# A change to a kernel

A Trainium2 kernel in raw Bass. Each change is traced through the code before it is run; then its result is given, and at the end why.

## The inputs

From the reference program:

~~~python
kernel_name = 'mk_gnn_ffn_d4_gnn_r16_bab3b4'
~~~

The reference program's inputs, by name, type and shape:

~~~text
x: float32 [625, 512]
src: int32 [20000]
dst: int32 [20000]
edge_attr_4: float32 [20000, 4]
edge_attr_8: float32 [20000, 8]
L0_gnn_W1: float32 [512, 512]
L0_gnn_b1: float32 [512]
L0_gnn_W2: float32 [512, 512]
L0_gnn_b2: float32 [512]
L0_ffn_Ws: float32 [512, 8]
L0_ffn_bs: float32 [8]
L0_ffn_W1: float32 [8, 512, 128]
L0_ffn_b1: float32 [8, 128]
L0_ffn_W2: float32 [8, 128, 512]
L0_ffn_b2: float32 [8, 512]
L1_gnn_W_up0: float32 [128, 128]
L1_gnn_W_up1: float32 [128, 128]
L1_gnn_W_mlp1: float32 [8, 64]
L1_gnn_W_mlp2: float32 [64, 64]
L1_gnn_W_mlp3: float32 [64, 64]
L1_gnn_W_mlp4: float32 [64, 512]
L1_gnn_W_out0: float32 [256, 128]
L1_gnn_W_out1: float32 [256, 128]
L1_ffn_W1: float32 [128, 512]
L1_ffn_b1: float32 [128]
L1_ffn_W2: float32 [128, 128]
L1_ffn_b2: float32 [128]
L1_ffn_W3: float32 [512, 128]
L1_ffn_b3: float32 [512]
L2_gnn_W: float32 [512, 1024]
L2_gnn_b: float32 [512]
L2_ffn_W_ih: float32 [4, 2048, 512]
L2_ffn_W_hh: float32 [4, 2048, 512]
L2_ffn_b_ih: float32 [4, 2048]
L2_ffn_b_hh: float32 [4, 2048]
L2_ffn_W_sel: float32 [4, 1536]
L2_ffn_b_sel: float32 [4]
L3_gnn_W_l: float32 [512, 512]
L3_gnn_b_l: float32 [512]
L3_gnn_W_r: float32 [512, 512]
L3_gnn_gamma: float32 [512]
L3_gnn_beta: float32 [512]
L3_ffn_w_q: float32 [512, 512]
L3_ffn_keys: float32 [8, 256, 2, 32]
L3_ffn_weight_down_embed: float32 [4096, 512]
L3_ffn_weight_up_embed: float32 [4096, 512]
~~~

## The kernel

This version passes the check below. Parts that the changes do not touch are left out, as marked.

~~~python
from contextlib import ExitStack
import numpy as np
import concourse.bass as bass
from concourse import mybir
F32 = mybir.dt.float32
F16 = mybir.dt.float16
BF16 = mybir.dt.bfloat16
I32 = mybir.dt.int32
U32 = mybir.dt.uint32
ALU = mybir.AluOpType
ACT = mybir.ActivationFunctionType
X_AXIS = mybir.AxisListType.X
ds = bass.ds
N = 625
D = 512
NT, TN = 5, 125
KC = D // 128
# ... lines 18 to 40 left out
def new_semaphore(nc, name):
    sem = nc.alloc_semaphore(name)
    LIVE.append(sem)
    return sem
# ... lines 45 to 50 left out
    def link(ins):
        count[0] += 1
        ins.then_inc(sem, 1)
        eng.wait_ge(sem, count[0])
# ... lines 55 to 59 left out
        def _(sp):
            for dst, src in pairs:
                sp.dma_start(dst, src).then_inc(loaded, 16)
            sp.wait_ge(loaded, 16 * len(pairs))
# ... lines 64 to 67 left out
        def _(sp):
            for dst, src in pairs:
                sp.dma_start(dst, src).then_inc(loaded, 16)
# ... lines 71 to 75 left out
        def _(sp):
            sp.wait_ge(loaded, total)
    LIVE.append(loaded)
def stage_constants(nc, x_in, x, ident, ones, iota):
    loaded = new_semaphore(nc, "x_loaded")
    made = new_semaphore(nc, "constants_made")
    with nc.Block() as block:
        @block.sync
        def _(sp):
            sp.dma_start(x[:], x_in.rearrange("(i p) d -> p i d", p=TN)).then_inc(loaded, 16)
            sp.wait_ge(loaded, 16)
# ... lines 87 to 95 left out
def stage_graph(nc, src_in, dst_in, dst_rows_in, iota, ident, ones, src_i, dst_f, adj, count, dis, rcount, bounds, more):
    RING = UT
    SETS = 3
    with ExitStack() as ctx:
        def sb(name, shape, dt):
            return ctx.enter_context(nc.sbuf_tensor(name, shape, dt))
# ... lines 102 to 130 left out
        step = new_semaphore(nc, "graph_dve_step")
# ... lines 132 to 146 left out
                def _(g):
                    nc.gpsimd.iota(unit_i[:], pattern=[[1, 1]], base=0, channel_multiplier=1).then_inc(unit_made, 1)
# ... lines 149 to 246 left out
def stage_layernorm(nc, tag, ident, x, xn, xt=None, chunk=None, tiles=NT):
    chunk = chunk or (lambda c: slice(c * 128, (c + 1) * 128))
    with ExitStack() as ctx:
# ... lines 250 to 255 left out
        ps = [ctx.enter_context(nc.psum_tensor(f"{tag}_ps{b}", [128, BANK], F32)) for b in range(2)]
        step = new_semaphore(nc, tag + "_step")
# ... lines 258 to 262 left out
        with nc.Block() as block:
            @block.vector
            def _(v):
                link = linker(v, step)
                for i in range(tiles):
                    last = nc.vector.bn_stats(stats[:, i, :], x[:, i, :])
                link(last)
                for i in range(tiles):
                    last = nc.vector.bn_aggr(mv[:, i, :], stats[:, i, :])
# ... lines 272 to 279 left out
            def _(a):
                a.wait_ge(var_ready, 1)
                nc.scalar.activation(root[:], var[:], ACT.Sqrt).then_inc(rooted, 1)
                if xt is not None:
                    for i in range(tiles):
                        a.wait_ge(turned, i + 1)
                        nc.scalar.copy(xt[:, :, i * TN:(i + 1) * TN], ps[i % 2][:, 0:KC * TN].rearrange("p (c n) -> p c n", c=KC)).then_inc(moved, 1)
# ... lines 287 to 296 left out
def stage_aggregate(nc, tag, src, adj, out_t):
    with ExitStack() as ctx:
        ps = [ctx.enter_context(nc.psum_tensor(f"{tag}_ps{b}", [128, BANK], F32)) for b in range(4)]
        summed = new_semaphore(nc, tag + "_summed")
# ... lines 301 to 304 left out
            def _(pe):
                for k, (c, at, n) in enumerate(jobs):
                    if k >= 4:
                        pe.wait_ge(moved, k - 3)
                    for s in range(NT):
                        m = nc.tensor.matmul(ps[k % 4][:, 0:n], src[:, s, c * 128:(c + 1) * 128], adj[:, s, at:at + n], start=(s == 0), stop=(s == NT - 1))
                    m.then_inc(summed, 1)
            @block.scalar
            def _(a):
                for k, (c, at, n) in enumerate(jobs):
                    a.wait_ge(summed, k + 1)
                    nc.scalar.copy(out_t[:, c, at:at + n], ps[k % 4][:, 0:n]).then_inc(moved, 1)
# ... lines 317 to 320 left out
        def _(v):
            for i in range(NT):
                nc.vector.tensor_scalar(out[:, i, :], x[:, i, :], col[:, i:i + 1], None, ALU.mult).then_inc(done, 1)
            v.wait_ge(done, NT)
def stage_gcn_project(nc, tag, z_t, w, bias, dis, out, x):
    with ExitStack() as ctx:
        tmp = [ctx.enter_context(nc.sbuf_tensor(f"{tag}_tmp{b}", [TN, D], F32)) for b in range(2)]
        ps = [ctx.enter_context(nc.psum_tensor(f"{tag}_ps{b}", [128, BANK], F32)) for b in range(2)]
        ready = new_semaphore(nc, tag + "_ready")
# ... lines 330 to 333 left out
            def _(pe):
                for i in range(NT):
                    if i >= 2:
                        pe.wait_ge(read, i - 1)
                    for c in range(KC):
                        m = nc.tensor.matmul(ps[i % 2][0:TN, :], z_t[:, c, i * TN:(i + 1) * TN], w[:, c, :], start=(c == 0), stop=(c == KC - 1))
                    m.then_inc(ready, 1)
# ... lines 341 to 353 left out
def weights_gcn(sb, w1_in, b1_in, w2_in, b2_in):
    w1, w2 = sb("gcn_w1", [128, KC, D]), sb("gcn_w2", [128, KC, D])
    b1, b2 = sb("gcn_b1", [TN, D]), sb("gcn_b2", [TN, D])
    return (w1, b1, w2, b2), [(w1[:], w1_in.rearrange("(c k) n -> k c n", k=128)), (w2[:], w2_in.rearrange("(c k) n -> k c n", k=128)),
                              (b1[:], rows(b1_in, TN)), (b2[:], rows(b2_in, TN))]
def layer_gcn(nc, x, ident, adj, dis, w1, b1, w2, b2):
    with ExitStack() as ctx:
        def sb(name, shape):
            return ctx.enter_context(nc.sbuf_tensor(name, shape, F32))
        xn, h, z_t = sb("gcn_xn", [TN, NT, D]), sb("gcn_h", [TN, NT, D]), sb("gcn_zt", [128, KC, N])
# ... lines 364 to 369 left out
def weights_experts(sb, ws_in, bs_in, w1_in, b1_in, w2_in, b2_in):
    ws, bs = sb("moe_ws", [128, KC, EXPERTS]), sb("moe_bs", [TN, EXPERTS])
    w1, b1 = sb("moe_w1", [128, EXPERTS, KC, EXPERT_F]), sb("moe_b1", [128, EXPERTS])
    w2, b2 = sb("moe_w2", [128, EXPERTS, D]), sb("moe_b2", [EXPERTS, D])
# ... lines 374 to 376 left out
def layer_experts(nc, x, ident, ones, ws, bs, w1, b1, w2, b2):
    with ExitStack() as ctx:
        def sb(name, shape, dt=F32):
            return ctx.enter_context(nc.sbuf_tensor(name, shape, dt))
        xn, xt = sb("moe_xn", [TN, NT, D]), sb("moe_xt", [128, KC, N])
        lg, mx = sb("moe_logits", [TN, NT, EXPERTS]), sb("moe_max", [TN, NT, 8])
        at, atf = sb("moe_at", [TN, NT, 8], U32), sb("moe_atf", [TN, NT])
# ... lines 384 to 392 left out
        S = {k: new_semaphore(nc, "moe_" + k) for k in ("step", "no_made", "lg_ready", "neg_ready", "exp_ready", "h_raw", "h_ready", "y_ready", "y_used", "g_turned", "g_moved")}
        with nc.Block() as block:
            @block.gpsimd
            def _(g):
                nc.gpsimd.iota(no_i[:], pattern=[[1, EXPERTS]], base=0, channel_multiplier=0).then_inc(S["no_made"], 1)
# ... lines 398 to 429 left out
            def _(a):
                a.wait_ge(S["neg_ready"], 1)
                for i in range(NT):
                    last = nc.scalar.activation(ex[:, i, :], lg[:, i, :], ACT.Exp, bias=neg[:, i:i + 1], accum_out=total[:, i:i + 1])
# ... lines 434 to 471 left out
def stage_edge_mlp(nc, feats_in, w1_in, w2_in, w3_in, h3_dram):
    CH = 500
    ROUNDS = E // CH // 4
    with ExitStack() as ctx:
        def sb(name, shape, dt=F32):
            return ctx.enter_context(nc.sbuf_tensor(name, shape, dt))
# ... lines 478 to 481 left out
        ps = [[ctx.enter_context(nc.psum_tensor(f"mlp_ps{b}{l}", [128, BANK], F32)) for l in range(3)] for b in range(2)]
# ... lines 483 to 485 left out
            def _(v):
                for w in (w1, w2, w3):
                    nc.vector.memset(w[:], 0.0).then_inc(cleared, 1)
                nc.vector.memset(warm[:], 0.0).then_inc(cleared, 1)
                v.wait_ge(cleared, 4)
# ... lines 491 to 496 left out
        seen = new_semaphore(nc, "mlp_seen")
# ... lines 498 to 509 left out
            def _(g):
                with g.Fori(0, ROUNDS) as i:
                    for b in range(2):
                        g.wait_ge(acted[b], i * 3 + 1)
                        for half in range(2):
                            g.dma_start(f[b][half * RADIAL:(half + 1) * RADIAL, :], feats_in[:, ds(i * (4 * CH) + (2 * b + half) * CH, CH)]).then_inc(fed[b], 16)
# ... lines 516 to 537 left out
def stage_up(nc, xt, up, up0_in, up1_in, up_dram):
    with ExitStack() as ctx:
        w0 = ctx.enter_context(nc.sbuf_tensor("up_w0", [MUL, MUL], F32))
        w1 = ctx.enter_context(nc.sbuf_tensor("up_w1", [MUL, MUL], F32))
        ps = [ctx.enter_context(nc.psum_tensor(f"up_ps{b}", [128, BANK], F32)) for b in range(NT)]
        load_all(nc, "up", [(w0[:], up0_in), (w1[:], up1_in)])
        ready, moved, stored = (new_semaphore(nc, "up_" + k) for k in ("ready", "moved", "stored"))
        with nc.Block() as block:
            @block.tensor
            def _(pe):
                for i in range(NT):
                    for c in range(4):
                        m = nc.tensor.matmul(ps[i][0:TN, c * MUL:(c + 1) * MUL], xt[:, c, i * TN:(i + 1) * TN], (w0 if c == 0 else w1)[:], start=True, stop=True, skip_group_check=True)
                    m.then_inc(ready, 1)
            @block.vector
            def _(v):
                for i in range(NT):
                    v.wait_ge(ready, i + 1)
                    nc.vector.tensor_scalar(up[:, i, :], ps[i][0:TN, :], MUL ** -0.5, None, ALU.mult).then_inc(moved, 1)
            @block.sync
            def _(sp):
                sp.wait_ge(moved, NT)
                sp.dma_start(up_dram.rearrange("(i p) d -> p i d", p=TN), up).then_inc(stored, 16)
                sp.wait_ge(stored, 16)
def stage_jobs(nc, iota, bounds, table, first_table, first_count):
    ROW0 = NT
    with ExitStack() as ctx:
        def sb(name, shape, dt=F32):
            return ctx.enter_context(nc.sbuf_tensor("jobs_" + name, shape, dt))
# ... lines 567 to 569 left out
        step = new_semaphore(nc, "jobs_step")
# ... lines 571 to 647 left out
def add_messages(nc, v, S, msg, acc, i, offset):
    v.wait_ge(S["acc"], i + 1)
    for b in range(2):
        part = msg[:, ds(offset + b * BANK, BANK)]
        last = nc.vector.tensor_tensor(part, acc[b][0:TN, :], part, ALU.add)
# ... lines 653 to 658 left out
        g.sem_inc(S["seen"], 1)
# ... lines 660 to 662 left out
    S = {k: new_semaphore(nc, f"{tag}_{k}") for k in ("tpw", "hot", "dot", "ws0", "out", "vec", "acc", "added", "idx", "seen", "cleared", "h3_in", "ready", "summed")}
    return S, [new_semaphore(nc, f"{tag}_snd_in{a}") for a in range(UT)]
def stage_first_messages(nc, up_dram, h3_dram, B, first_table, first_count, msg):
    S, snd_in = message_semaphores(nc, "fm")
    with ExitStack() as ctx:
        ps_w = [ctx.enter_context(nc.psum_tensor(f"fm_psw{a}", [128, BANK], F32)) for a in range(UT)]
        acc = [ctx.enter_context(nc.psum_tensor(f"fm_acc{a}", [128, BANK], F32)) for a in range(2)]
# ... lines 670 to 673 left out
            def _(sp):
                with sp.Fori(0, bound(sp)) as i:
                    tile = table_load(sp, first_table, 0, i, ET - UT)
                    sp.wait_ge(S["tpw"], i * UT + UT)
                    sp.dma_start(B["h3"][0:HIDDEN, :], h3_dram[:, ds(tile * TE, UNIT)]).then_inc(S["h3_in"], 16)
            @block.gpsimd
            def _(g):
                with g.Fori(0, bound(g)) as i:
                    load_edges(nc, g, S, snd_in, B, up_dram, i, table_load(g, first_table, 0, i, ET - UT))
# ... lines 683 to 709 left out
def stage_message_out(nc, tag, msg, wo0_in, wo1_in, ident, x, out, tiles):
    with ExitStack() as ctx:
        w0 = ctx.enter_context(nc.sbuf_tensor(tag + "_w0", [128, 2, MUL], F32))
        w1 = ctx.enter_context(nc.sbuf_tensor(tag + "_w1", [128, 2, MUL], F32))
        mt = [ctx.enter_context(nc.sbuf_tensor(f"{tag}_mt{b}", [128, 8, TN], F32)) for b in range(2)]
        ps_t = [ctx.enter_context(nc.psum_tensor(f"{tag}_pst{b}", [128, BANK], F32)) for b in range(4)]
        ps_o = [ctx.enter_context(nc.psum_tensor(f"{tag}_pso{b}", [128, BANK], F32)) for b in range(2)]
        load_all(nc, tag, [(w0[:], wo0_in.rearrange("(c k) n -> k c n", k=128)), (w1[:], wo1_in.rearrange("(c k) n -> k c n", k=128))])
        turned, moved, ready, used = (new_semaphore(nc, f"{tag}_{k}") for k in ("turned", "moved", "ready", "used"))
        scale = (2 * MUL) ** -0.5 / 10.0
        with nc.Block() as block:
# ... lines 721 to 738 left out
            def _(a):
                for i, t in enumerate(tiles):
                    if i >= 2:
                        a.wait_ge(ready, i - 1)
                    for b in range(2):
                        k = 2 * i + b
                        a.wait_ge(turned, k + 1)
                        nc.scalar.copy(mt[i % 2][:, 4 * b:4 * b + 4, :], ps_t[k % 4][:, 0:4 * TN].rearrange("p (c n) -> p c n", c=4)).then_inc(moved, 1)
            @block.vector
            def _(v):
                for i, t in enumerate(tiles):
                    v.wait_ge(ready, i + 1)
                    nc.vector.scalar_tensor_tensor(out[:, i, 0:MUL], ps_o[i % 2][0:TN, 0:MUL], scale, x[:, i, 0:MUL], ALU.mult, ALU.add)
                    vec = lambda rows: rows[:, i, MUL:D].rearrange("p (u m) -> p m u", m=3)
                    nc.vector.scalar_tensor_tensor(vec(out), ps_o[i % 2][0:TN, MUL:D].rearrange("p (m u) -> p m u", m=3), scale, vec(x), ALU.mult, ALU.add).then_inc(used, 1)
def layer_tensor_product(nc, x, x_first, ident, src_in, dst_in, bounds, whh, msg, attrs_in, feats_in, up0_in, up1_in, w1_in, w2_in, w3_in, w4_in,
                         wo0_in, wo1_in, up_dram, h3_dram):
    at = [0]
    def spare(parts, cols, dt=F32):
        lo, at[0] = at[0], at[0] + 2 * cols
        return whh[0:parts, lo:lo + 2 * cols].bitcast(dt)
    B = {"y": spare(TE, ET * 4), "y3": spare(TE, ET * 4), "w4": spare(128, D), "iota": spare(128, GROUPS * TN), "src_i": spare(TE, ET, I32), "dst_f": spare(TE, ET),
         "h3": spare(128, UNIT)}
    for k, cols, dt in (("idx", 1, I32), ("snd", D, F32), ("hot", TN, F32), ("ws0", MUL, F32), ("dot", MUL, F32), ("m", 1024, F32)):
        B[k] = [spare(TE, cols, dt) for a in range(UT)]
    table = spare(1, 3 * (SHADOW + 1), I32).rearrange("p (k n) -> p k n", k=3)
    stage_edge_mlp(nc, feats_in, w1_in, w2_in, w3_in, h3_dram)
    with ExitStack() as ctx:
        def sb(name, shape, dt=F32):
            return ctx.enter_context(nc.sbuf_tensor(name, shape, dt))
        xn = spare(TN, NT * D).rearrange("p (t d) -> p t d", t=NT)
        xt = spare(128, 4 * N).rearrange("p (c n) -> p c n", c=4)
        up = spare(TN, NT * D).rearrange("p (t d) -> p t d", t=NT)
        first_table, first_count = sb("first_jobs", [1, 3, FIRST_JOBS], I32), sb("first_count", [1, 1], I32)
        numbers, dst_i = spare(128, GROUPS * TN, I32), spare(TE, ET, I32)
        load_all(nc, "tp", [(B["y"], attrs_in), (B["w4"][0:HIDDEN, :], w4_in), (B["src_i"], src_in), (dst_i, dst_in)])
        stage_layernorm(nc, "tp_ln", ident, x, xn, xt, lambda c: slice(0, MUL) if c == 0 else slice(MUL + c - 1, D, 3))
        stage_up(nc, xt, up, up0_in, up1_in, up_dram)
        step, numbered, padded = (new_semaphore(nc, "tp_" + k) for k in ("step", "numbered", "padded"))
        with nc.Block() as block:
            @block.vector
            def _(v):
                link = linker(v, step)
                link(nc.vector.tensor_scalar(B["y"], B["y"], SILU_2MOM / HIDDEN ** 0.5, None, ALU.mult))
                link(nc.vector.tensor_scalar(B["y3"], B["y"], 3.0 ** -0.5, None, ALU.mult))
                link(nc.vector.tensor_copy(B["dst_f"], dst_i))
                v.wait_ge(numbered, 1)
                link(nc.vector.tensor_copy(B["iota"], numbers))
            @block.gpsimd
            def _(g):
                nc.gpsimd.memset(B["w4"][HIDDEN:128, :], 0.0).then_inc(padded, 1)
                nc.gpsimd.memset(B["h3"][HIDDEN:128, :], 0.0).then_inc(padded, 1)
                g.wait_ge(padded, 2)
                nc.gpsimd.iota(numbers, pattern=[[1, GROUPS * TN]], base=0, channel_multiplier=0).then_inc(numbered, 1)
# ... lines 793 to 796 left out
def layer_ode(nc, x, x_first, ident, ones, B, src_msg, w1t_in, b1_in, w2t_in, b2_in, b2_row_in, w3_in, w3t_in, b3_in, b3_row_in, whh_in, whh):
    up_dram, h3_dram, table, msg, wo0_in, wo1_in = src_msg
    STEPS = N - 1
    DT = 1.0 / STEPS
    UN = 4
    CHUNK = GATES // 2
    with ExitStack() as ctx:
        def sb(name, shape, dt=F32):
            return ctx.enter_context(nc.sbuf_tensor(name, shape, dt))
        def spare(lo, cols):
            return whh[:, lo:lo + 2 * cols].bitcast(F32)
        top = CELLS * CELL_COLS - 2 * 2560
# ... lines 809 to 815 stand in the diff
        b3_wide = spare(top + 2 * 1536, KC * 96).rearrange("p (c n) -> p c n", c=KC)
        b2_parts, m0_parts = (sb("ode_" + k, [128, 128], BF16) for k in ("b2_parts", "m0_parts"))
        part16 = sb("ode_part16", [96, 128], BF16)
        ones16 = sb("ode_ones16", [128, 1], BF16)
        a_col = sb("ode_a", [128, 1])
        warm = sb("ode_warm", [128, 1])
        busy_w, busy_x = sb("ode_busy_w", [128, 128], F16), sb("ode_busy_x", [128, 512], F16)
        b_col = [sb(f"ode_b_{q}", [128, 4]) for q in range(UN)]
# ... lines 824 to 841 stand in the diff
        with nc.Block() as block:
# ... lines 843 to 850 stand in the diff
                    m = nc.tensor.matmul(ps_a[:, 0:128], w3[:, c, :], w1t[:, c, :], start=(c == 0), stop=(c == KC - 1))
                m.then_inc(S["ps"], 1)
                for c in range(KC):
                    nc.tensor.matmul(ps_u[:, 0:1], w1t[:, c, :], b3[:, c:c + 1], start=(c == 0), stop=(c == KC - 1))
                for c in range(KC):
                    m = nc.tensor.matmul(ps_z[:, 0:1], w1t[:, c, :], xt[:, c, 0:1], start=(c == 0), stop=(c == KC - 1))
                m.then_inc(S["ps"], 1)
                pe.wait_ge(S["b3_wide"], KC)
                for c in range(KC):
                    m = nc.tensor.matmul(ps_o[0][0:96, 0:128], b3_wide[:, c, :], w1t[:, c, :], start=(c == 0), stop=(c == KC - 1))
                m.then_inc(S["ps"], 1)
            @block.vector
            def _(v):
                link = linker(v, S["step"])
# ... lines 865 to 868 left out
                        link(nc.vector.tensor_copy(parts[p:p + 1, :], part16[p:p + 1, :]))
                        link(nc.vector.tensor_tensor(wide[:], wide[:], part16[:], ALU.subtract))
                link(nc.vector.memset(b3_wide, 0.0))
                for c in range(KC):
                    nc.vector.tensor_scalar(b3_wide[:, c, :], b3_wide[:, c, :], b3[:, c:c + 1], None, ALU.add).then_inc(S["b3_wide"], 1)
                split_rows(b2_wide, b2_parts)
# ... lines 875 to 893 stand in the diff
            return m
        def busy(cols, rounds=BUSY):
            for _ in range(rounds):
                for j in range(4):
                    nc.tensor.matmul(ps_busy[32 * j:32 * j + 32, 0:cols], busy_w[:, 32 * j:32 * j + 32], busy_x[:, 0:cols], start=True, stop=True, skip_group_check=True)
# ... lines 899 to 947 left out
        def steps_tensor(pe, i, fill, gap):
            for r in range(UN):
                k = i * (4 * UN) + 4 * r
                b = b_col[r]
                for s in range(4):
                    fill(6 * r + (0, 2, 3, 4)[s], BUSY_A)
                    pe.wait_ge(S["a"], k + (s + 1))
                    quarters(ps_a, w2t, a_col[:], False, True).then_inc(S["wa"], 1)
                    if s == 0:
                        pe.wait_ge(S["zb"], i * (2 * UN) + (2 * r + 1))
                        quarters(ps_u, ident, zh[:], True, False)
                        fill(6 * r + 1, BUSY_B)
                    elif s == 1:
                        quarters(ps_u, ident, zh[:], True, False)
                        pe.wait_ge(S["zb"], i * (2 * UN) + (2 * r + 2))
# ... lines 963 to 973 left out
                    if s < 3:
                        quarters(ps_u, mt_full if s == 2 else mt_half, b[:, s:s + 1], False, True).then_inc(S["wu"], 1)
                    else:
                        quarters(ps_z, mt_sixth, b[:, 3:4], False, True).then_inc(S["wz"], 1)
                    quarters(ps_a, b2_parts, ones16[:], True, False)
        def steps_scalar(a, i):
            for r in range(UN):
                for s in range(4):
                    if s == 0:
                        a.wait_ge(S["wz"], i * UN + (r + 1))
                        nc.scalar.activation(a_col[:], ps_z[:, 0:1], ACT.Tanh).then_inc(S["a"], 1)
                        nc.scalar.activation(zh[:], ps_z[:, 0:1], ACT.Identity, bias=m0h[:]).then_inc(S["zb"], 1)
                        a.wait_ge(S["out"], i * UN + (r + 1))
                    else:
                        a.wait_ge(S["wu"], i * (3 * UN) + (3 * r + s))
                        nc.scalar.activation(a_col[:], ps_u[:, 0:1], ACT.Tanh).then_inc(S["a"], 1)
                    a.wait_ge(S["wa"], i * (4 * UN) + (4 * r + s + 1))
                    nc.scalar.activation(b_col[r][:, s:s + 1], ps_a[:, 0:1], ACT.Tanh).then_inc(S["b"], 1)
                    if s == 0:
                        nc.scalar.activation(zf[:], ps_z[:, 0:1], ACT.Identity, bias=m0f[:]).then_inc(S["zb"], 1)
        def step_sum(v, i, r):
# ... lines 995 to 1000 left out
            nc.vector.tensor_tensor(sums[:, ds(i * UN + (r + 1), 1)], psum_b[:], b[:, 3:4], ALU.add).then_inc(S["out"], 1)
        with nc.Block() as block:
            @block.sync
            def _(sp):
                with sp.Fori(0, SHADOW + 1) as i:
                    tile = table_load(sp, table, 0, i, ET - UT)
                    sp.wait_ge(M["tpw"], i * UT + UT)
                    sp.dma_start(B["h3"][0:HIDDEN, :], h3_dram[:, ds(tile * TE, UNIT)]).then_inc(M["h3_in"], 16)
            @block.gpsimd
            def _(g):
                with g.Fori(0, SHADOW) as i:
                    load_edges(nc, g, M, snd_in, B, up_dram, i, table_load(g, table, 0, i, ET - UT))
            @block.tensor
            def _(pe):
# ... lines 1015 to 1017 left out
                quarters(ps_z, ident, z0[:], True, True).then_inc(S["wz"], 1)
                quarters(ps_a, b2_parts, ones16[:], True, False)
# ... lines 1020 to 1027 left out
            def _(a):
                nc.scalar.activation(warm[:], b2[:], ACT.Tanh)
                with a.Fori(0, SHADOW) as i:
                    steps_scalar(a, i)
# ... lines 1032 to 1051 left out
        with nc.Block() as block:
            @block.tensor
            def _(pe):
                with pe.Fori(SHADOW, STEPS // UN) as i:
                    steps_tensor(pe, i, lambda n, cols: busy(cols) if n else None, lambda r, s: None)
            @block.scalar
            def _(a):
                with a.Fori(SHADOW, STEPS // UN) as i:
                    steps_scalar(a, i)
            @block.vector
            def _(v):
                with v.Fori(SHADOW, STEPS // UN) as i:
# ... lines 1064 to 1069 stand in the diff
                link = linker(v, new_semaphore(nc, "ode_scan"))
                a_buf, b_buf, w = sums, sums2, 1
                while w < N:
                    link(nc.vector.tensor_copy(b_buf[:, 0:w], a_buf[:, 0:w]))
                    link(nc.vector.tensor_tensor(b_buf[:, w:N], a_buf[:, w:N], a_buf[:, 0:N - w], ALU.add))
                    a_buf, b_buf, w = b_buf, a_buf, 2 * w
                assert a_buf is sums
                link(nc.vector.tensor_scalar(sums[:], sums[:], DT / 6, None, ALU.mult))
# ... lines 1078 to 1093 stand in the diff
    PIECES = KC * GATES // PIECE
    raw = [ctx.enter_context(nc.sbuf_tensor(f"split_raw{b}", [128, PIECE], F32)) for b in range(2)]
    big = ctx.enter_context(nc.sbuf_tensor("split_big", [128, PIECE], F32))
    rest = ctx.enter_context(nc.sbuf_tensor("split_rest", [128, PIECE], F32))
    piece_in = [new_semaphore(nc, f"split_in{b}") for b in range(2)]
    scaled = new_semaphore(nc, "split_scaled")
    step = new_semaphore(nc, "split_step")
    seen = new_semaphore(nc, "split_seen")
    @block.sync
    def _(sp):
        sp.sem_inc(scaled, 2)
        with sp.Fori(0, CELLS) as s:
            for m in range(PIECES):
                sp.wait_ge(scaled, s * PIECES + (m + 1))
                c, part = m // (GATES // PIECE), m % (GATES // PIECE)
                sp.dma_start(raw[m % 2][:], whh_in[:, ds((s * KC + c) * GATES + part * PIECE, PIECE)]).then_inc(piece_in[m % 2], 16)
    @block.gpsimd
    def _(g):
        with g.Fori(0, CELLS) as s:
            for m in range(PIECES):
# ... lines 1114 to 1118 left out
                nc.gpsimd.tensor_scalar(big[:], raw[m % 2][:], 64.0, None, ALU.mult).then_inc(scaled, 1)
                g.wait_ge(scaled, s * PIECES + (m + 3))
                g.sem_inc(seen, 1)
                nc.gpsimd.tensor_copy(hi, big[:]).then_inc(step, 1)
                g.wait_ge(step, k + 1)
                g.sem_inc(seen, 1)
                nc.gpsimd.tensor_tensor(rest[:], big[:], hi, ALU.subtract).then_inc(step, 1)
                g.wait_ge(step, k + 2)
                g.sem_inc(seen, 1)
                nc.gpsimd.tensor_scalar(rest[:], rest[:], 2048.0, None, ALU.mult).then_inc(step, 1)
                g.wait_ge(step, k + 3)
                g.sem_inc(seen, 1)
                nc.gpsimd.tensor_copy(lo, rest[:]).then_inc(step, 1)
def stage_mean_project(nc, tag, xt, z_t, w_self, w_mean, bias, rcount, h):
    with ExitStack() as ctx:
        tmp = [ctx.enter_context(nc.sbuf_tensor(f"{tag}_tmp{b}", [TN, D], F32)) for b in range(2)]
        ps = [ctx.enter_context(nc.psum_tensor(f"{tag}_ps{b}", [128, BANK], F32)) for b in range(4)]
        ready = new_semaphore(nc, tag + "_ready")
# ... lines 1137 to 1149 left out
            def _(v):
                for i in range(NT):
                    v.wait_ge(ready, i + 1)
                    nc.vector.scalar_tensor_tensor(tmp[i % 2][:], ps[2 * (i % 2) + 1][0:TN, :], rcount[:, i:i + 1], bias[:], ALU.mult, ALU.add).then_inc(read, 1)
                    v.wait_ge(read, i + 1)
                    nc.vector.tensor_tensor(h[:, i, :], ps[2 * (i % 2)][0:TN, :], tmp[i % 2][:], ALU.add).then_inc(done, 1)
                v.wait_ge(done, NT)
def stage_add(nc, tag, x, parts):
    step = new_semaphore(nc, tag + "_added")
    with nc.Block() as block:
        @block.vector
        def _(v):
            link = linker(v, step)
            for part in parts:
                for i in range(NT):
                    last = nc.vector.tensor_tensor(x[:, i, :], x[:, i, :], part[:, i, :], ALU.add)
                link(last)
def layer_mean(nc, x, ident, adj, rcount, w_in, b_in):
    with ExitStack() as ctx:
        def sb(name, shape):
            return ctx.enter_context(nc.sbuf_tensor(name, shape, F32))
        w, b = sb("sage_w", [128, 2 * KC, D]), sb("sage_b", [TN, D])
        xn, xt, z_t = sb("sage_xn", [TN, NT, D]), sb("sage_xt", [128, KC, N]), sb("sage_zt", [128, KC, N])
# ... lines 1173 to 1179 left out
QUADS = CELLS * 16
BLOCKS, BLOCK = 3, 156
EARLY = N - BLOCKS * BLOCK
def stage_input_gates(nc, xt, wih_in, bias_a_in, bias_b_in, bias, scale, xg):
    STORE = 2 * KC
    with ExitStack() as ctx:
        def sb(name, shape, dt=F32):
            return ctx.enter_context(nc.sbuf_tensor(name, shape, dt))
# ... lines 1188 to 1190 left out
        ps = [ctx.enter_context(nc.psum_tensor(f"ig_ps{b}", [128, BANK], F32)) for b in range(4)]
        S = {k: new_semaphore(nc, "ig_" + k) for k in ("ready", "moved", "bias", "bias_in")}
# ... lines 1193 to 1197 left out
            def _(sp):
                sp.dma_start(bias[:], bias_a_in).then_inc(S["bias_in"], 16)
                sp.dma_start(bb[:], bias_b_in).then_inc(S["bias_in"], 16)
                for l in range(groups):
                    if l >= 2:
                        sp.wait_ge(S["ready"], (l - 1) * STORE)
                    sp.dma_start(w[l % 2][:], wih_in[l * STORE:(l + 1) * STORE].rearrange("u k (c m) -> k u c m", c=KC)).then_inc(w_in[l % 2], 16)
            @block.scalar
            def _(a):
                for l in range(groups):
                    a.wait_ge(S["moved"], STORE * (l + 1))
                    a.dma_start(xg[l // 2, l % 2, :, 0:EARLY, :], out[l % 2][:]).then_inc(stored[l % 2], 16)
                for b in range(2):
                    a.wait_ge(stored[b], 16 * groups // 2)
# ... lines 1212 to 1236 left out
def stage_input_logits(nc, xt, wselx, bsel, xsel):
    with ExitStack() as ctx:
        ps = [ctx.enter_context(nc.psum_tensor(f"il_ps{b}", [128, BANK], F32)) for b in range(2)]
        ready, step = (new_semaphore(nc, "il_" + k) for k in ("ready", "step"))
        with nc.Block() as block:
            @block.tensor
            def _(pe):
                for b, (at, n) in enumerate(HALVES):
                    for c in range(KC):
                        m = nc.tensor.matmul(ps[b][0:CELLS, 0:n], wselx[:, c, :], xt[:, c, at:at + n], start=(c == 0), stop=(c == KC - 1))
                m.then_inc(ready, 1)
            @block.vector
            def _(v):
# ... lines 1250 to 1253 left out
                for b, (at, n) in enumerate(HALVES):
                    last = nc.vector.tensor_scalar(xsel[0:CELLS, at:at + n], ps[b][0:CELLS, 0:n], bsel[:], None, ALU.add)
                link(last)
def stage_lstm(nc, whh, xt, wih_in, bias, scale, xg, xsel, pairs, wsel, ident, gsel, hist):
    UN = 2
    LOOPS = (N - 1) // UN
# ... lines 1260 to 1263 left out
    with ExitStack() as ctx:
        def sb(name, shape, dt=F32):
            return ctx.enter_context(nc.sbuf_tensor(name, shape, dt))
# ... lines 1267 to 1290 left out
        S = {k: new_semaphore(nc, "lstm_" + k) for k in (
            "xg0_in", "init", "c_ready", "o", "w_ready", "h_made", "hp_ready", "logits", "best", "rows_first", "rows_out", "evac_a", "evac_o",
            "gates", "out_gate", "acted", "out_acted", "fi", "tanh_c", "kept", "seen_v", "seen_a", "seen_g", "seen_pe", "xg_used", "late_used", "late_moved", "late_stored")}
        with nc.Block() as block:
# ... lines 1295 to 1332 left out
            def _(v):
# ... lines 1334 to 1357 left out
                def step(k):
# ... lines 1359 to 1382 left out
                last = (LOOPS - 1) * UN
# ... lines 1384 to 1534 left out
def stage_hist_out(nc, hist, ident, x):
    with ExitStack() as ctx:
        ps = [ctx.enter_context(nc.psum_tensor(f"ho_ps{b}", [128, BANK], F32)) for b in range(2)]
# ... lines 1538 to 1540 left out
            def _(pe):
                for i in range(NT):
                    if i >= 2:
                        pe.wait_ge(used, i - 1)
                    for c in range(KC):
                        m = nc.tensor.transpose(ps[i % 2][0:TN, c * 128:(c + 1) * 128], hist[:, i * TN:(i + 1) * TN, c], ident[:])
                    m.then_inc(turned, 1)
            @block.vector
            def _(v):
                for i in range(NT):
                    v.wait_ge(turned, i + 1)
                    nc.vector.scalar_tensor_tensor(x[:, i, :], ps[i % 2][0:TN, :], 1.0 / 2048, x[:, i, :], ALU.mult, ALU.add).then_inc(used, 1)
def layer_lstm(nc, x, ident, whh, wih_in, bih_in, bhh_in, wsel_h_in, wsel_x_in, bsel_in, pairs_in, gsel_in, xg):
    with ExitStack() as ctx:
        def sb(name, shape):
            return ctx.enter_context(nc.sbuf_tensor(name, shape, F32))
# ... lines 1557 to 1559 left out
        bias, scale = sb("l_bias", [128, QUADS]), sb("l_scale", [128, QUADS])
        wselx = sb("l_wselx", [128, KC, CELLS])
        loads = begin_loads(nc, "lsel", [(wcell[:], wsel_h_in), (wselx[:], wsel_x_in), (bsel[:], bsel_in), (pairs[:], pairs_in), (gsel[:], gsel_in)])
        with nc.sbuf_tensor("l_xn", [TN, NT, D], F32) as xn:
            stage_layernorm(nc, "l_ln", ident, x, xn, xt)
        stage_input_gates(nc, xt, wih_in, bih_in, bhh_in, bias, scale, xg)
        hist = sb("l_hist", [128, N, KC])
        xsel = sb("l_xsel", [128, N])
        end_loads(nc, loads)
        stage_input_logits(nc, xt, wselx, bsel, xsel)
        step = new_semaphore(nc, "l_wsel_step")
        with nc.Block() as block:
            @block.vector
            def _(v):
                link = linker(v, step)
                for c in range(2 * KC):
                    last = nc.vector.tensor_tensor(wsel[:, c, :].rearrange("p (e o) -> p e o", e=CELLS), wcell[:, c, :].unsqueeze(2).broadcast_to([128, CELLS, CELLS]),
                                                   wcell[:, c, :].unsqueeze(1).broadcast_to([128, CELLS, CELLS]), ALU.subtract)
                link(last)
                link(nc.vector.tensor_scalar(wsel[:], wsel[:], PAIR_SCALE / 2, None, ALU.mult))
        stage_lstm(nc, whh, xt, wih_in, bias, scale, xg, xsel, pairs, wsel, ident, gsel, hist)
        stage_hist_out(nc, hist, ident, x)
def layer_batchnorm(nc, x, ident, adj, rcount, wl_in, bl_in, wr_in, gamma_in, beta_in):
    with ExitStack() as ctx:
        def sb(name, shape):
            return ctx.enter_context(nc.sbuf_tensor(name, shape, F32))
        wl, wr, bl = sb("bn_wl", [128, KC, D]), sb("bn_wr", [128, KC, D]), sb("bn_bl", [TN, D])
        gamma, beta = sb("bn_gamma", [TN, D]), sb("bn_beta", [TN, D])
        xn, xt, z_t, h = sb("bn_xn", [TN, NT, D]), sb("bn_xt", [128, KC, N]), sb("bn_zt", [128, KC, N]), sb("bn_h", [TN, NT, D])
        sq = sb("bn_sq", [TN, NT, D])
        mean, var, root, r, t = (sb("bn_" + k, [TN, D]) for k in ("mean", "var", "root", "r", "t"))
        allones = sb("bn_ones", [TN, TN])
        loads = begin_loads(nc, "bn", [(wl[:], wl_in.rearrange("(c k) n -> k c n", k=128)), (wr[:], wr_in.rearrange("(c k) n -> k c n", k=128)),
                            (bl[:], rows(bl_in, TN)), (gamma[:], rows(gamma_in, TN)), (beta[:], rows(beta_in, TN))])
        stage_layernorm(nc, "bn_ln", ident, x, xn, xt)
        stage_aggregate(nc, "bn_a", xn, adj, z_t)
        end_loads(nc, loads)
        stage_mean_project(nc, "bn_p", xt, z_t, wr, wl, bl, rcount, h)
        ps = [ctx.enter_context(nc.psum_tensor(f"bn_ps{b}", [128, BANK], F32)) for b in range(2)]
        made, ready, step, squared, summed, rooted = (new_semaphore(nc, "bn_" + k) for k in ("made", "ready", "step", "squared", "summed", "rooted"))
        with nc.Block() as block:
            @block.gpsimd
            def _(g):
                nc.gpsimd.memset(allones[:], 1.0).then_inc(made, 1)
            @block.tensor
            def _(pe):
                pe.wait_ge(made, 1)
# ... lines 1607 to 1609 left out
                for i in range(NT):
                    pe.wait_ge(squared, i + 1)
                    m = nc.tensor.matmul(ps[1][0:TN, :], allones[:], sq[:, i, :], start=(i == 0), stop=(i == NT - 1))
                m.then_inc(summed, 1)
            @block.scalar
            def _(a):
                for i in range(NT):
                    a.wait_ge(ready, i + 1)
                    nc.scalar.activation(sq[:, i, :], h[:, i, :], ACT.Square).then_inc(squared, 1)
                a.wait_ge(ready, NT + 1)
                nc.scalar.activation(root[:], var[:], ACT.Sqrt).then_inc(rooted, 1)
# ... lines 1621 to 1626 stand in the diff
                    nc.vector.tensor_tensor(h[:, i, :], h[:, i, :], mean[:], ALU.subtract).then_inc(ready, 1)
                v.wait_ge(summed, 2)
                nc.vector.tensor_scalar(var[:], ps[1][0:TN, :], 1.0 / N, LN_EPS, ALU.mult, ALU.add).then_inc(ready, 1)
                v.wait_ge(rooted, 1)
                link(nc.vector.reciprocal(r[:], root[:]))
                newton_rsqrt(nc, link, r[:], var[:], t[:])
                link(nc.vector.tensor_tensor(r[:], r[:], gamma[:], ALU.mult))
                for i in range(NT):
                    last = nc.vector.tensor_tensor(sq[:, i, :], h[:, i, :], r[:], ALU.mult)
                link(last)
                for i in range(NT):
# ... lines 1638 to 1646 stand in the diff
    loads = [(wq[:], wq_in.rearrange("(c k) n -> k c n", k=128)), (keys[:], keys_in), (wd[:], wd_in), (wu[:], wu_in.rearrange("(c k) n -> k c n", k=128))]
    return (wq, keys, wd, wu), loads
def layer_peer(nc, x, ident, loads, wq, keys, wd, wu):
    with ExitStack() as ctx:
        def sb(name, shape, dt=F32):
            return ctx.enter_context(nc.sbuf_tensor(name, shape, dt))
        xn, xt, qt = sb("pe_xn", [TN, NT, D]), sb("pe_xt", [128, KC, N]), sb("pe_qt", [128, KC, N])
        stage_layernorm(nc, "pe_ln", ident, x, xn, xt)
# ... lines 1655 to 1658 left out
        ps_o = ctx.enter_context(nc.psum_tensor("pe_pso", [128, BANK], F32))
        jobs = [(c, at, n) for c in range(KC) for at, n in HALVES]
        q_ready, q_moved = new_semaphore(nc, "pe_q_ready"), new_semaphore(nc, "pe_q_moved")
        with nc.Block() as block:
# ... lines 1663 to 1671 left out
            def _(a):
                for k, (c, at, n) in enumerate(jobs):
                    a.wait_ge(q_ready, k + 1)
                    nc.scalar.activation(qt[:, c, at:at + n], ps_q[k % 2][:, 0:n], ACT.Copy, scale=float(1.0 / np.sqrt(1.0 + 1e-5))).then_inc(q_moved, 1)
        def two(name, shape, dt=F32):
# ... lines 1677 to 1682 left out
        step = [new_semaphore(nc, f"pe_step{p}") for p in range(2)]
        S = {k: new_semaphore(nc, "pe_" + k) for k in ("sims", "simmed", "neg", "exp", "heads", "shares", "joined", "gated", "down", "gelu", "turned", "wt", "out", "added", "seen", "seen_g", "seen_a", "cleared", "zeroed")}
# ... lines 1685 to 1687 left out
        with nc.Block() as block:
# ... lines 1689 to 1719 left out
            def _(a):
                a.wait_ge(S["cleared"], 1)
                nc.scalar.activation(warm_out[:], warm[:], ACT.Exp)
                def copy_sims(g):
# ... lines 1724 to 1726 left out
                    for p in range(2):
                        if g >= 1:
                            if h == 0 and p == 0:
                                a.sem_inc(S["seen_a"], 1)
                            a.wait_ge(step[p], (g - 1) * STEPS_HEAD + SIM_FREE)
# ... lines 1732 to 1736 left out
                for g in range(NT * PAIR_HEADS):
# ... lines 1738 to 1740 left out
                    for p in range(2):
                        a.wait_ge(step[p], g * STEPS_HEAD + TOP_MADE)
# ... lines 1743 to 1795 left out
                            v.sem_inc(S["seen"], 1)
# ... lines 1797 to 1804 left out
                            v.sem_inc(S["seen"], 1)
# ... lines 1806 to 1821 left out
                        v.sem_inc(S["seen"], 1)
                        v.wait_ge(S["exp"], h * 2 + (i * HEADS + 2))
                        v.sem_inc(S["seen"], 1)
# ... lines 1825 to 1834 left out
        def _(sp):
            sp.dma_start(out.rearrange("(i p) d -> p i d", p=TN), x[:]).then_inc(stored, 16)
            sp.wait_ge(stored, 16)
# ... lines 1838 to 1844 left out
        def sb(name, shape, dt=F32):
            return ctx.enter_context(nc.sbuf_tensor(name, shape, dt))
# ... lines 1847 to 1869 left out
                def _(v):
                    for i in range(NT):
                        nc.vector.tensor_tensor(adj[:, i, i * TN:(i + 1) * TN], adj[:, i, i * TN:(i + 1) * TN], ident[0:TN, 0:TN], ALU.subtract).then_inc(cleared, 1)
                    v.wait_ge(cleared, NT)
# ... lines 1874 to 1963 left out
~~~

## The check

Each version is built for the chip and then run in the instruction-level simulator with its race detector on. The run must end, and the outputs must be finite and agree with the reference within bounds. A version can fail by a data race, a semaphore race, a deadlock, NaN or inf, wrong values, a read of memory that it has not written, or a refusal by the build. The simulator fills memory that was never written with NaN and refuses most reads of bytes that still belong to an earlier tile. The race detector takes semaphore waits and drains, with what follows from them, as order. Queue order serves between TensorE's matmuls and transposes, except in the row-tile case below; on another engine it does not order a compute instruction's write after an earlier compute instruction's read, whatever the distance. It also counts as data races, when nothing orders them, two engines on one PSUM bank and 32-partition quadrant, reads included; two matmuls from different row tiles of one tiling mode into one bank and quadrant; and two Pool instructions in which different Q7 cores both read or both write the same 16 partitions, the cores being counted from each operand's start partition. A wait on an engine's compute instruction covers its earlier compute instructions. Most reads of SBUF or PSUM bytes last written under another tensor's name are refused, padding included.

## Change 1, to the kernel above

~~~diff
--- before.py
+++ after.py
@@ -809,7 +809,7 @@
         xn, xt = sb("ode_xn", [TN, 1, D]), spare(top, KC * TN).rearrange("p (c n) -> p c n", c=KC)
         w1t, w3 = (spare(top + 2 * at, KC * 128).rearrange("p (c n) -> p c n", c=KC) for at in (512, 1024))
         w2t, w3t = sb("ode_w2t", [128, 128]), sb("ode_w3t", [128, D])
-        b1, b2, b3, b3r = sb("ode_b1", [128, 1]), sb("ode_b2", [128, 1]), sb("ode_b3", [128, KC]), sb("ode_b3r", [1, D])
+        b1, b2, b3, b3r = sb("ode_b1", [128, 1]), sb("ode_b2", [128, 1]), sb("ode_b3", [128, KC]), sb("ode_rows", [33, D])
         mt_half, mt_full, mt_third, mt_sixth = (sb("ode_mt" + k, [128, 128]) for k in ("_half", "_full", "_third", "_sixth"))
         m0h, m0f, z0, zh, zf = (sb("ode_" + k, [128, 1]) for k in ("m0h", "m0f", "z0", "zh", "zf"))
         b2_wide, m0_wide = (sb("ode_" + k, [96, 128]) for k in ("b2_wide", "m0_wide"))
@@ -824,18 +824,17 @@
         part, psum_b = sb("ode_part", [128, 1]), sb("ode_p", [128, 1])
         sums = sb("ode_sums", [128, N])
         sums2 = sb("ode_sums2", [128, N])
-        ramp_i, ramp = sums2[0:1, :].bitcast(I32), sb("ode_ramp", [1, N])
-        onesrow = sb("ode_ones", [1, TN])
+        ramp_i, ramp = sums2[32:33, :].bitcast(I32), sb("ode_ramp", [33, N])
         ps_a, ps_u, ps_z = (ctx.enter_context(nc.psum_tensor("ode_ps" + k, [128, BANK], F32)) for k in "auz")
         ps_o = [ctx.enter_context(nc.psum_tensor(f"ode_pso{b}", [128, BANK], F32)) for b in range(2)]
         BUSY, BUSY_A, BUSY_B = 2, 384, 320
         MORE, EVENT_GAP = 64, 192
         ps_busy = ctx.enter_context(nc.psum_tensor("ode_busy", [128, BANK], F32))
         load_all(nc, "ode", [(w1t, w1t_in.rearrange("(c k) n -> k c n", k=128)), (w2t[:], w2t_in), (w3, w3_in.rearrange("(c k) n -> k c n", k=128)),
-                             (w3t[:], w3t_in), (b1[:], b1_in), (b2[:], b2_in), (b3[:], b3_in), (b3r[:], b3_row_in),
+                             (w3t[:], w3t_in), (b1[:], b1_in), (b2[:], b2_in), (b3[:], b3_in), (b3r[32:33, :], b3_row_in),
                              (b2_wide[:], rows(b2_row_in, 96))])
         stage_layernorm(nc, "ode_ln", ident, x_first, xn, xt, tiles=1)
-        S = {k: new_semaphore(nc, "ode_" + k) for k in ("step", "made", "b3_wide", "ps", "ps_z0", "setup", "a", "b", "wa", "wu", "wz", "zb", "p", "s", "out", "outused")}
+        S = {k: new_semaphore(nc, "ode_" + k) for k in ("step", "made", "b3_wide", "ps", "ps_z0", "setup", "a", "b", "wa", "wu", "wz", "zb", "p", "s", "out", "scaled")}
         M, snd_in = message_semaphores(nc, "sm")
         ps_w = [ctx.enter_context(nc.psum_tensor(f"sm_psw{a}", [128, BANK], F32)) for a in range(UT)]
         acc = ps_o
@@ -843,8 +842,23 @@
             @block.gpsimd
             def _(g):
                 nc.gpsimd.iota(ramp_i, pattern=[[1, N]], base=0, channel_multiplier=0).then_inc(S["made"], 1)
-                nc.gpsimd.memset(onesrow[:], 1.0).then_inc(S["made"], 1)
+                g.wait_ge(S["made"], 1)
                 nc.gpsimd.memset(ones16[:], 1.0).then_inc(S["made"], 1)
+                nc.gpsimd.memset(busy_w[:], 0.0).then_inc(S["made"], 1)
+                nc.gpsimd.memset(busy_x[:], 0.0).then_inc(S["made"], 1)
+                nc.gpsimd.memset(b3r[0:32, :], 0.0).then_inc(S["made"], 1)
+                nc.gpsimd.memset(ramp[0:32, :], 0.0).then_inc(S["made"], 1)
+                g.wait_ge(S["made"], 6)
+                nc.gpsimd.tensor_copy(ramp[32:33, :], ramp_i).then_inc(S["made"], 1)
+                nc.gpsimd.memset(ramp[0:1, :], 1.0).then_inc(S["made"], 1)
+                nc.gpsimd.tensor_copy(b3r[0:1, :], xn[0:1, 0, :]).then_inc(S["made"], 1)
+                g.wait_ge(S["made"], 9)
+                nc.gpsimd.tensor_scalar(ramp[32:33, :], ramp[32:33, :], DT, None, ALU.mult).then_inc(S["made"], 1)
+            @block.scalar
+            def _(a):
+                a.wait_ge(S["ps"], 1)
+                for mt, scale in ((mt_half, DT / 2), (mt_full, DT), (mt_third, DT / 3), (mt_sixth, DT / 6)):
+                    nc.scalar.activation(mt[:], ps_a[:, 0:128], ACT.Copy, scale=scale).then_inc(S["scaled"], 1)
             @block.tensor
             def _(pe):
                 for c in range(KC):
@@ -875,19 +889,12 @@
                 v.wait_ge(S["ps"], 3)
                 link(nc.vector.tensor_scalar(m0_wide[:], ps_o[0][0:96, 0:128], DT, None, ALU.mult))
                 split_rows(m0_wide, m0_parts)
-                link(nc.vector.tensor_scalar(mt_half[:], ps_a[:, 0:128], DT / 2, None, ALU.mult))
-                link(nc.vector.tensor_scalar(mt_full[:], ps_a[:, 0:128], DT, None, ALU.mult))
-                link(nc.vector.tensor_scalar(mt_third[:], ps_a[:, 0:128], DT / 3, None, ALU.mult))
-                link(nc.vector.tensor_scalar(mt_sixth[:], ps_a[:, 0:128], DT / 6, None, ALU.mult))
                 link(nc.vector.tensor_scalar(m0f[:], ps_u[:, 0:1], DT, None, ALU.mult))
                 link(nc.vector.tensor_scalar(m0h[:], ps_u[:, 0:1], DT / 2, None, ALU.mult))
                 link(nc.vector.tensor_tensor(z0[:], ps_z[:, 0:1], b1[:], ALU.add))
                 link(nc.vector.memset(sums[:, 0:1], 0.0))
-                link(nc.vector.memset(busy_w[:], 0.0))
-                link(nc.vector.memset(busy_x[:], 0.0))
-                v.wait_ge(S["made"], 3)
-                link(nc.vector.tensor_copy(ramp[:], ramp_i))
-                link(nc.vector.tensor_scalar(ramp[:], ramp[:], DT, None, ALU.mult))
+                v.wait_ge(S["made"], 10)
+                v.wait_ge(S["scaled"], 4)
         def quarters(ps, w, col, start, stop):
             for j in range(4):
                 m = nc.tensor.matmul(ps[32 * j:32 * j + 32, 0:1], w[:, 32 * j:32 * j + 32], col, start=start, stop=stop, skip_group_check=True)
@@ -1064,6 +1071,7 @@
                     for r in range(UN):
                         step_sum(v, i, r)
             split_weights(nc, block, ctx, whh_in, whh)
+        ps_out = (*ps_o, ps_a, ps_u, ps_busy)
         with nc.Block() as block:
             @block.vector
             def _(v):
@@ -1078,16 +1086,14 @@
                 v.sem_inc(S["setup"], 1)
                 for i in range(NT):
                     v.wait_ge(S["ps_z0"], i + 1)
-                    nc.vector.tensor_tensor(x[:, i, :], x[:, i, :], ps_o[i % 2][0:TN, :], ALU.add).then_inc(S["outused"], 1)
+                    nc.vector.tensor_tensor(x[:, i, :], x[:, i, :], ps_out[i][0:TN, :], ALU.add)
             @block.tensor
             def _(pe):
+                for i in range(NT):
+                    nc.tensor.matmul(ps_out[i][0:TN, :], ramp[:, i * TN:(i + 1) * TN], b3r[:], start=True, stop=False)
                 pe.wait_ge(S["setup"], 1)
                 for i in range(NT):
-                    if i >= 2:
-                        pe.wait_ge(S["outused"], i - 1)
-                    nc.tensor.matmul(ps_o[i % 2][0:TN, :], onesrow[:], xn[0:1, 0, :], start=True, stop=False)
-                    nc.tensor.matmul(ps_o[i % 2][0:TN, :], ramp[:, i * TN:(i + 1) * TN], b3r[:], start=False, stop=False)
-                    nc.tensor.matmul(ps_o[i % 2][0:TN, :], sums[:, i * TN:(i + 1) * TN], w3t[:], start=False, stop=True).then_inc(S["ps_z0"], 1)
+                    nc.tensor.matmul(ps_out[i][0:TN, :], sums[:, i * TN:(i + 1) * TN], w3t[:], start=False, stop=True).then_inc(S["ps_z0"], 1)
     stage_message_out(nc, "mout", msg, wo0_in, wo1_in, ident, x, x, range(NT))
 def split_weights(nc, block, ctx, whh_in, whh):
     PIECE = 512
@@ -1621,6 +1627,9 @@
             @block.vector
             def _(v):
                 link = linker(v, step)
+                for i in range(NT):
+                    last = nc.vector.tensor_tensor(xn[:, i, :], x[:, i, :], xn[:, i, :], ALU.add)
+                link(last)
                 v.wait_ge(summed, 1)
                 link(nc.vector.tensor_scalar(mean[:], ps[0][0:TN, :], 1.0 / N, None, ALU.mult))
                 for i in range(NT):
@@ -1638,9 +1647,8 @@
                     last = nc.vector.tensor_tensor(h[:, i, :], sq[:, i, :], beta[:], ALU.add)
                 link(last)
                 for i in range(NT):
-                    last = nc.vector.scalar_tensor_tensor(sq[:, i, :], h[:, i, :], 0.0, xn[:, i, :], ALU.max, ALU.add)
+                    last = nc.vector.scalar_tensor_tensor(x[:, i, :], h[:, i, :], 0.0, xn[:, i, :], ALU.max, ALU.add)
                 link(last)
-        stage_add(nc, "bn", x, [sq])
 def weights_peer(sb, wq_in, keys_in, wd_in, wu_in):
     wq, keys = sb("pe_wq", [128, KC, D]), sb("pe_keys", [128, 2, KEYS])
     wd, wu = sb("pe_wd", [128, KC, KEYS]), sb("pe_wu", [128, 2, D])
~~~

### Trace

1. The hunks, in order.
- 809: `b3r` becomes `ode_rows`, [33, D].
- 824: `ramp_i` moves to `sums2[32:33]`, `ramp` becomes [33, N], `onesrow` goes; `b3_row_in` loads into `b3r[32:33]`; semaphore `outused` becomes `scaled`.
- 843: GpSimd takes the `busy_w` and `busy_x` memsets and builds `ramp` and `b3r`, counting on `made`; a new ScalarE part writes the four `mt_*` from `ps_a`, counting on `scaled`.
- 875: VectorE loses those instructions and waits for `made` 10 and `scaled` 4.
- 1064: `ps_out = (ps_o[0], ps_o[1], ps_a, ps_u, ps_busy)`.
- 1078: one K=33 matmul replaces two K=1 matmuls and is issued ahead of the `setup` wait; the `outused` waits go.
- 1621: batchnorm adds `x` into `xn` first.
- 1638: the last operation writes `x`; `stage_add` goes.

2. Counting `made`. The iota gives 1 and GpSimd waits for 1. Five memsets (`ones16`, `busy_w`, `busy_x`, `b3r[0:32]`, `ramp[0:32]`) give 2 to 6, then the wait for 6. The copy into `ramp[32:33]`, the memset of `ramp[0:1]` and the copy into `b3r[0:1]` give 7 to 9, then the wait for 9. The `tensor_scalar` gives 10, which VectorE awaits. Could different increments meet one wait? Each GpSimd wait equals the total issued so far, and later increments stand behind it. 10 is the final total, so every wait has exactly one set of increments.

3. Overwrites on GpSimd. `ramp[0:1]` and `b3r[0:1]` are first zeroed, then rewritten after `g.wait_ge(S["made"], 6)`. `ramp[32:33]` is copied (7) and scaled in place after the wait for 9. `ramp_i` is written before the wait for 1 and read after the wait for 6. Each dependency has its wait.

4. Q7 cores. The check counts cores from each operand's start partition, so an operand starting at 32 puts core 0 on partitions 32 to 47. A race needs two unordered Pool instructions in which different cores both read or both write the same 16 partitions. Group 1 is the iota alone, writing partition 32 with core 0. The wait for 1 keeps it apart from the 128-partition memsets, where core 2 writes 32 to 47. Group 2 has five memsets, all starting at partition 0, with core k on 16k to 16k+15 throughout. Group 3 is the mixed one:
- copy: reads partition 32, writes partition 32, core 0;
- memset `ramp[0:1]`: writes partition 0, core 0;
- copy from `xn[0:1, 0, :]`: reads and writes partition 0, core 0.

All of group 3 uses core 0, and the 16-partition blocks 0 to 15 and 32 to 47 differ besides. Group 4 is one instruction. It is ordered ahead of later Pool work by the block end. No pair meets the condition.

5. Legality. No GpSimd operand lies in PSUM. Start partitions are 0 or 32. The int32 to fp32 copy has a single input, with values below 625, exact in fp32. ScalarE `ACT.Copy` with a float `scale` from PSUM to SBUF in fp32 is an ACTIVATE with an immediate scale, as the Trainium skill's "ScalarE: Activation LUTs" describes. It has the form of the `qt` evacuation in `layer_peer`. The matmul has lhsT [33, 125] and rhs [33, 512], both from partition 0, and an output of [125, 512] fp32, which is one bank. The shapes agree.

6. PSUM in the setup block. TensorE writes `ps_a` and increments `ps` to 1 on its last matmul. It then writes `ps_u` and `ps_z` (2) and `ps_o[0]` (3). ScalarE waits for 1 and reads only `ps_a`, four times. Does another engine touch that bank meanwhile? TensorE has moved on to other tensors, each a full [128, BANK]. VectorE's printed reads are `ps_o[0]`, `ps_u` and `ps_z`, and its four `ps_a` reads are removed. Lines 865 to 868, part of `split_rows`, are left out; the printed part uses SBUF tiles only. The next write to `ps_a`, `quarters(ps_a, b2_parts, ...)`, is in the following block, behind `v.wait_ge(S["scaled"], 4)`. ScalarE has the bank to itself.

7. Every byte under its name. `ramp` rows 0 to 31 are zeroed, row 0 is then 1.0, and row 32 is j·DT. `b3r` rows 0 to 31 are zeroed, row 0 is then `xn[0]`, and row 32 comes from the DMA in `load_all`, which waits `16 * len(pairs)`. All 33 rows of both operands are written, so no NaN enters the product. `ramp_i` is a view of `sums2`, written and read under that one name, and the scan overwrites it several blocks later. `xn` comes from the preceding `stage_layernorm`.

8. Values. out[n, :] = 1·xn[0, :] + Σ over rows 1 to 31 of 0·0 + ramp[n]·b3[:]. For i=0 the columns are 0:125, for i=2 they are 250:375, and for i=4 they are 500:625, ending at N. This equals the two removed matmuls.

9. The final block. Five `start=True` matmuls go to five different banks, so no start clears the written-bits of another group. By the Trainium skill's "PSUM — Partial Sum Buffer", a start clears only its own bank on the quadrants written. M=125 covers all four quadrants, and each second matmul adds onto columns 0:512. Both matmuls into a bank start at row 0. K=33 and K=128 do not form two row tiles of one tiling mode, so queue order holds between them.

Do the early matmuls, issued before `setup`, collide with anything? The last readers of `ps_a`, `ps_u` and `ps_o` are in earlier blocks. The scan touches only `sums` and `sums2`. With the `outused` waits gone, VectorE reads bank i after `ps_z0` reaches i+1, while TensorE writes only banks i+1 to 4, and no bank is reused. `setup` and `ps_z0` keep their counts of 1 and 5.

10. The final adds no longer increment anything, while `stage_message_out` reads `x` next. In the passing code nothing waited for `outused` 4 or 5, because the waits ran only to i−1 = 3. The last two adds therefore rested on the block end already, and so must the others now. The block-end code is not printed. Freed tiles and `ps_z` see no new access.

11. Batchnorm. VectorE rewrites `xn` at the start of the block. Its earlier readers are in `stage_layernorm` and `stage_aggregate`, which are closed blocks. In the printed lines of this block TensorE reads `h`, `sq` and `allones`; lines 1607 to 1609 are left out. `link(last)` follows the five adds, and several links separate the reads of `x` from the final writes to `x`. The result is max(h, 0) + (x + xn), the same sum as before up to rounding. The removed `stage_add` took only its own `bn_added` semaphore with it, and the final `link(last)` closes the writes.

12. Space. Extra partitions cost no bytes per partition, `onesrow` frees 500 bytes, and no PSUM tensor is added.

13. Weighing. No step found a certain fault. The riskiest new accesses are the GpSimd operations starting at partition 32 and ScalarE's reads of `ps_a`. The first are closed by the waits on `made` for 1, 6 and 9, the second by `a.wait_ge(S["ps"], 1)` and `v.wait_ge(S["scaled"], 4)`. A smaller risk remains that the K=33 and K=128 pair in one bank is treated as a conflict. The forecast is a pass.

Verdict before the run: it passes the check (chance of passing: 80 in 100).

### Result

The version passed the check.

## Why change 1 passed

A near version failed with a data race:

~~~text
RaceCondition: Serialization hazard (Pool instruction with Q7 core 0 writing SBUF partitions 32-47 then Pool instruction with Q7 core 2 writing SBUF partitions 32-47): the earlier instruction is Pool instruction #71 and engine Pool is only synchronized with Pool instructions through #70 when the current instruction issues; two Q7 cores both reading, or both writing, the same 16 SBUF partitions at the same time can corrupt data and hang the Pool engine (seen on trn2 hardware). Make the Pool engine wait for the earlier instruction's completion before it issues the current one.
Earlier instruction:
[cut]
~~~

From that version to this one:

~~~diff
--- before.py
+++ after.py
@@ -843,4 +843,5 @@
             def _(g):
                 nc.gpsimd.iota(ramp_i, pattern=[[1, N]], base=0, channel_multiplier=0).then_inc(S["made"], 1)
+                g.wait_ge(S["made"], 1)
                 nc.gpsimd.memset(ones16[:], 1.0).then_inc(S["made"], 1)
                 nc.gpsimd.memset(busy_w[:], 0.0).then_inc(S["made"], 1)
~~~

The change moves `ramp_i` to `sums2[32:33, :]` and puts several new writes on the GpSimd queue directly behind the iota. The check counts Q7 cores from each operand's start partition, so the iota writes partitions 32-47 with core 0. The following `memset(ones16[:], 1.0)` spans 128 partitions from 0 and writes 32-47 with core 2. The two touch different tensors, yet the check's rule, repeated in the message, forbids two cores writing the same 16 partitions unordered. `g.wait_ge(S["made"], 1)` holds the memsets until the iota completes.

The near version lacks only that line. It fails with core 0 and then core 2 on partitions 32-47, Pool being synchronized through #70 while #71 is the earlier instruction. #71 is likely the iota and the later one likely the `ones16` memset; the message is cut before naming them. Before the change the same pair stood unwaited, but `sums2[0:1, :]` put both on core 0 for partitions 0-15.

The message reports the hazard as seen on trn2. This kernel on the chip: not run.

The trace in hindsight. One detail of step 11 is false: the printed TensorE lines of that block read only `allones` and `sq`; the printed read of `h` by another engine is ScalarE's, and any TensorE read of `h` lies in the left-out lines 1607 to 1609. It did not affect the verdict. Step 4 decided it, naming the iota on core 0, the 128-partition memsets on core 2 and the wait for 1 between them, the pair that the message likely reports. Step 2's counts hold: 1, 2 to 6, 7 to 9, 10.

Steps 6 and 11 rested partly on left-out lines, and step 10 on the unprinted block end. Step 9's claim that K=33 and K=128 matmuls from row 0 keep queue order was a reading of the check's wording. The pass settles these doubts for the simulator only.

To carry over. When a change moves a GpSimd operand to a start partition other than 0, number the Q7 cores from each operand's start for neighbouring Pool instructions, even on different tensors. Where nothing else orders two Pool instructions in which different cores both write, or both read, the same 16 partitions, the check requires a completion wait or an explicit drain between them.
